# A change to a kernel

A Trainium2 kernel in raw Bass. Each change is traced through the code before it is run; then its result is given, and at the end why.

## The inputs

From the reference program:

~~~python
kernel_name = 'mk_sandwich_d2_jaxref_r8_330f76'
~~~

The reference program's inputs, by name, type and shape:

~~~text
L0_attn_hidden_states: float32 [8, 256, 256]
L0_attn_W_qkv: float32 [8192, 256]
L0_attn_W_z: float32 [4096, 256]
L0_attn_W_a: float32 [32, 256]
L0_attn_W_b: float32 [32, 256]
L0_attn_conv_w: float32 [8192, 4]
L0_attn_A_log: float32 [32]
L0_attn_dt_bias: float32 [32]
L0_attn_norm_w: float32 [128]
L0_attn_W_out: float32 [256, 4096]
L0_ffn_gate_w: float32 [16, 256]
L0_ffn_w_gate: float32 [16, 256, 176]
L0_ffn_w_up: float32 [16, 256, 176]
L0_ffn_w_down: float32 [16, 176, 256]
L0_ffn_sw_gate: float32 [256, 352]
L0_ffn_sw_up: float32 [256, 352]
L0_ffn_sw_down: float32 [352, 256]
L1_attn_Wq: float32 [256, 2048]
L1_attn_Wk: float32 [256, 512]
L1_attn_Wv: float32 [256, 512]
L1_attn_Wo: float32 [2048, 256]
L1_attn_pol_dir: float32 [16]
L1_attn_pol_WA: float32 [256, 32]
L1_attn_pol_WB: float32 [256, 32]
L1_attn_pol_gate: float32 [16]
L1_attn_gtp_gamma: float32 [16]
L1_ffn_lut: float32 [16]
L1_ffn_gate_idx: int32 [688, 256]
L1_ffn_up_idx: int32 [688, 256]
L1_ffn_down_idx: int32 [256, 688]
~~~

## The kernel

This version passes the check below. Parts that the changes do not touch are left out, as marked.

~~~python
from contextlib import ExitStack
import numpy as np
import concourse.bass as bass
from concourse import mybir
ALU = mybir.AluOpType
ACT = mybir.ActivationFunctionType
AX = mybir.AxisListType
F32 = mybir.dt.float32
I32 = mybir.dt.int32
U32 = mybir.dt.uint32
P = 128
B, S, H = 8, 256, 256
TOK = B * S
NT = TOK // P
KT = H // P
LN_EPS = 1e-5
HV, HK, DK = 32, 16, 128
TAPS = 4
NF = 4
LEVELS = 5
DELTA_EPS = 1e-6
STEPS = HK * B
def wait(eng, sem, value):
    if isinstance(value, int) and value <= 0:
        return
    eng.wait_ge(sem, value)
# ... lines 27 to 80 left out
def normalise(nc, c, tag, src, first=False, last=None):
    with ExitStack() as stack:
# ... lines 83 to 116 left out
        def _(vec):
# ... lines 118 to 122 left out
            def statistics(of, mv, var):
# ... lines 124 to 129 left out
                nc.vector.tensor_scalar(var[:, :], mv[:, :, 1], LN_EPS, None, ALU.add).then_inc(var_ready, 1)
# ... lines 131 to 145 left out
            if last is None:
                statistics(c.x, mv_x, var_x)
                vec.wait_ge(rstd_ready, 1 if first else 2)
                for t in range(NT):
                    nc.vector.tensor_scalar(xn[:, t, :], c.x[:, t, :], mv_x[:, t, 0:1], rstd_x[:, t:t + 1],
                                            ALU.subtract, ALU.mult).then_inc(xn_ready, 1)
        if last is None:
            @block.tensor
            def _(pe):
                for u in range(NT // 2):
# ... lines 156 to 158 left out
                    for k in range(KT):
                        for i in range(2):
                            ins = nc.tensor.transpose(pt[u % 4][:, (2 * k + i) * P:(2 * k + i + 1) * P],
                                                      xn[:, 2 * u + i, k * P:(k + 1) * P], c.ident[:, :])
                    ins.then_inc(turned, 1)
            @block.scalar
            def _(act):
                for u in range(NT // 2):
                    act.wait_ge(turned, u + 1)
                    nc.scalar.activation(c.xnT[:, :, u * S:(u + 1) * S],
                                         pt[u % 4][:, :].rearrange("p (k t) -> p k t", k=KT),
                                         ACT.Copy).then_inc(copied, 1)
        inner.close()
        m.clear()
def delta_gates(nc, c, w_ab, a_log, dt_bias, g_dram):
    with ExitStack() as stack:
# ... lines 175 to 185 left out
        th = m.sb("g_th", [P, NT, HV])
# ... lines 187 to 196 left out
        def _(sp):
            sp.dma_start(wab[:, :, :], w_ab).then_inc(loaded, 16)
            sp.dma_start(dtb[:, :], dt_bias[None, :].to_broadcast([P, HV])).then_inc(loaded, 16)
            sp.dma_start(alog[:, :], a_log[None, :].to_broadcast([P, HV])).then_inc(loaded, 16)
# ... lines 201 to 204 left out
        def _(pe):
# ... lines 206 to 219 left out
            for t in range(NT):
                ins = nc.tensor.transpose(pgT[t // 4][:, (t % 4) * P:(t % 4 + 1) * P], c.G[:, t, :], c.ident[:, :])
# ... lines 222 to 224 left out
        def _(vec):
# ... lines 226 to 232 left out
            for i in range(2):
                vec.wait_ge(projected, i + 1)
                half = slice(8 * i, 8 * i + 8)
                done(nc.vector.tensor_tensor(u[:, half, :], pab[i][:, :, 0:HV],
                                             dtb[:, None, :].to_broadcast([P, 8, HV]), ALU.add))
                done(nc.vector.tensor_copy(c.beta[:, half, :], pab[i][:, :, HV:2 * HV]))
            done(nc.vector.scalar_tensor_tensor(out=mn[:, :, :], in0=u[:, :, :], scalar=-1.0, in1=u[:, :, :],
                                                op0=ALU.mult, op1=ALU.min))
            vec.wait_ge(act_done, 4)
            done(nc.vector.scalar_tensor_tensor(out=sp_[:, :, :], in0=u[:, :, :], scalar=0.0, in1=ln[:, :, :],
                                                op0=ALU.max, op1=ALU.add))
            nc.vector.scalar_tensor_tensor(out=g[:, :, :], in0=sp_[:, :, :], scalar=-1.0,
                                           in1=ea[:, None, :].to_broadcast([P, NT, HV]),
                                           op0=ALU.mult, op1=ALU.mult).then_inc(g_ready, 1)
            done(nc.vector.tensor_scalar(c.beta[:, :, :], th[:, :, :], 0.5, 0.5, ALU.mult, ALU.add))
# ... lines 248 to 253 left out
        def _(act):
# ... lines 255 to 260 left out
            nc.scalar.activation(th[:, :, :], c.beta[:, :, :], ACT.Tanh, scale=0.5).then_inc(act_done, 1)
        inner.close()
        m.clear()
def delta_rule(nc, c, w_qkv, w_z, conv_w, w_out, norm_w, g_dram, steps=STEPS):
    EPS_Q = DELTA_EPS * 4.0 * DK
    with ExitStack() as stack:
        m = Memory(nc, stack)
        wp = m.sb("wp", [P, KT, NF, P])
        wz = m.sb("wz", [P, KT, 2 * P])
        cw = m.sb("cw", [P, HK, NF, TAPS])
# ... lines 271 to 276 left out
        cv = m.sb("cv", [P, NF, S])
        th = m.sb("th", [P, NF, S])
        s2 = m.sb("s2", [P, NF, S])
# ... lines 280 to 285 left out
        sc = m.sb("sc", [P, 2, 2])
# ... lines 287 to 290 left out
        dec = m.sb("dec", [P, 2, 3 * P])
        up = [m.sb(f"up_{u}", [P, 8, 2, P]) for u in range(2)]
        dg = [x[:, 0:2, :, :].rearrange("p n h t -> p (n h) t") for x in up]
        cm = m.sb("cm", [P, LEVELS, 4, P])
        RT = [m.sb(f"RT_{u}", [P, 2, 4, P]) for u in range(2)]
        R, T = [x[:, 0] for x in RT], [x[:, 1] for x in RT]
        seed = m.sb("seed", [P, 4, P])
        cwj = m.sb("cwj", [P, NF, TAPS])
        W = m.sb("W", [P, 4, P])
# ... lines 300 to 310 left out
        X0, X1, X2, X3 = (m.ps(f"dx{i}") for i in range(4))
        LV = [m.ps("dLVA"), m.ps("dLVB")]
        TL = [m.ps("dTLA"), m.ps("dTLB")]
        names = ("w_loaded wz_loaded wo_loaded misc_loaded xb_loaded grow_loaded "
                 "qkv_done z_done ssum_done vt_done gram_done s1_done tr_done s64_done r64_done "
                 "z0_done a21_done z1_done o_done ogT_done out_done "
                 "tap_done conv_done thqk_done thv_done silu_done sq_done thz_done zs_done ns_done rk_done "
                 "sc_done kn_done cols_done arg_done dec_done up_done dg_done r1_done t1_done r_done cm_done "
                 "w_done tr_copied s64_copied r64_copied V_done z0_copied v1_done z1_copied oss_done "
# ... lines 320 to 332 left out
        def _(sp):
# ... lines 334 to 337 left out
            def load_decays(j):
                h0, t0 = fixed(2 * head(j)), fixed(seq(j) * S)
                wait(sp, s["arg_done"], 2 * j)
                sp.dma_start(grow[:, :, :], g_dram[None, bass.ds(h0, 2), bass.ds(t0, S)]
                             .to_broadcast([P, 2, S])).then_inc(s["grow_loaded"], 16)
# ... lines 343 to 361 left out
        def _(pe):
            mm, tr = nc.tensor.matmul, nc.tensor.transpose
            def project(j):
                pe.wait_ge(s["w_loaded"], 16 * (head(j) + 1))
                for bank, f0 in ((X0, 0), (X1, 2)):
# ... lines 367 to 370 left out
                    for f in (f0, f0 + 1):
                        for k in range(KT):
                            ins = mm(bank[:, (f - f0) * S:(f - f0 + 1) * S], wp[:, k, f, :],
                                     c.xnT[:, k, bass.ds(seq(j) * S, S)], start=(k == 0), stop=(k == KT - 1))
                    ins.then_inc(s["qkv_done"], 1)
            def project_z(j, n):
                t, k = n // KT, n % KT
                if n == 0:
                    pe.wait_ge(s["wz_loaded"], 16 * (head(j) + 1))
                    pe.wait_ge(s["xb_loaded"], 16 * (j + 1))
                    wait(pe, s["zs_done"], j)
                ins = mm(X2[:, t * S:(t + 1) * S], xb[:, k, t * P:(t + 1) * P], wz[:, k, :],
                         start=(k == 0), stop=(k == KT - 1))
                if n == 3:
# ... lines 385 to 391 stand in the diff
                                 start=True, stop=True)
                ins.then_inc(s["ssum_done"], 1)
            def turn_v(j):
                pe.wait_ge(s["silu_done"], 2 * (j + 1))
                for t in range(2):
                    for h in range(2):
# ... lines 398 to 406 stand in the diff
                pe.wait_ge(s["og_done"], j + 1)
                for i in range(4):
                    ins = tr(X3[:, i * P:(i + 1) * P], og[:, i, :], c.ident[:, :])
                ins.then_inc(s["ogT_done"], 1)
            def project_out(j, n):
                t, h = n // 2, n % 2
                if n == 0:
                    pe.wait_ge(s["wo_loaded"], 16 * (head(j) + 1))
                    pe.wait_ge(s["ogT_copied"], j + 1)
                ins = mm(X3[:, t * S:(t + 1) * S], ogT[:, 2 * t + h, :], wo[:, h, :],
                         start=(h == 0), stop=(h == 1))
                if n == 3:
                    ins.then_inc(s["out_done"], 1)
            def join(j, u, l, a):
                pe.wait_ge(s["cm_done"], LEVELS * j + l + 1)
                if l == 0:
                    pe.wait_ge(s["t1_done"], j + 1)
                wait(pe, s["tr_copied"], 2 * (LEVELS * j + l - 1) + a + 1)
                for i in (2 * a, 2 * a + 1):
                    ins = mm(LV[a][:, (i % 2) * P:(i % 2 + 1) * P], cm[:, l, i, :], T[u][:, i, :],
                             start=True, stop=True)
                ins.then_inc(s["s1_done"], 1)
            def grow_inverse(j, u, l, a):
                pe.wait_ge(s["w_done"], 2 * (LEVELS * j + l) + a + 1)
                if l:
                    pe.wait_ge(s["r_done"], 2 * ((LEVELS - 1) * j + l - 1) + a + 1)
                for i in (2 * a, 2 * a + 1):
                    o = (i % 2) * P
                    ins = mm(LV[a][:, 2 * P + o:3 * P + o], R[u][:, i, :], W[:, i, :], start=True, stop=True)
                    if l == LEVELS - 1:
                        ins = mm(LV[a][:, o:o + P], W[:, i, :], R[u][:, i, :], start=True, stop=True)
                ins.then_inc(s["tr_done"], 1)
            def join64(j, u, front):
                pe.wait_ge(s["tr_copied"], 2 * LEVELS * (j + 1))
                if front:
                    pe.wait_ge(s["up_done"], 4 * (j + 2))
                for i in range(4):
                    ins = mm(TL[0][64:P, i * 64:(i + 1) * 64], dg[u][:, i, 64:P], T[u][:, i, 0:64],
                             start=True, stop=True)
                ins.then_inc(s["s64_done"], 1)
            def corner64(j, u):
                pe.wait_ge(s["s64_copied"], j + 1)
                for i in range(4):
                    ins = mm(TL[1][0:64, i * 64:(i + 1) * 64], s64[:, i, :], R[u][:, i, 64:P],
                             start=True, stop=True)
                ins.then_inc(s["r64_done"], 1)
            def solve0(j, u):
                pe.wait_ge(s["r64_copied"], j + 1)
                for h in range(2):
                    ins = mm(TL[0][:, h * P:(h + 1) * P], R[u][:, h, :], V[u][:, 0, h, :], start=True, stop=True)
                ins.then_inc(s["z0_done"], 1)
            def carry(j, u):
                pe.wait_ge(s["z0_copied"], j + 1)
                for h in range(2):
                    ins = mm(TL[1][:, h * P:(h + 1) * P], up[u][:, 2, h, :], Z0[:, h, :], start=True, stop=True)
                ins.then_inc(s["a21_done"], 1)
            def solve1(j, u):
                pe.wait_ge(s["v1_done"], j + 1)
                for h in range(2):
                    ins = mm(TL[0][:, h * P:(h + 1) * P], R[u][:, 2 + h, :], V1[:, h, :], start=True, stop=True)
                ins.then_inc(s["z1_done"], 1)
            def output_of_0(j, u):
                wait(pe, s["acc_done"], j)
                for t in range(2):
                    for h in range(2):
                        mm(X3[:, (2 * t + h) * P:(2 * t + h + 1) * P], up[u][:, 4 + 2 * t, h, :], Z0[:, h, :],
                           start=(t == 0 and h == 0), stop=(t == 0), skip_group_check=True)
            def output_of_1(j, u):
                pe.wait_ge(s["z1_copied"], j + 1)
                for h in range(2):
                    ins = mm(X3[:, (2 + h) * P:(3 + h) * P], up[u][:, 3, h, :], Z1[:, h, :],
                             start=False, stop=True, skip_group_check=True)
                ins.then_inc(s["o_done"], 1)
            def body(j, u):
                front, levels, tail, out = parts(j)
                v = 1 - u
                if front:
# ... lines 484 to 486 left out
                if tail:
                    join64(j - 1, v, levels)
                if levels:
                    join(j, u, 0, 0)
                if out:
                    project_out(j - 2, 0)
                if levels:
                    join(j, u, 0, 1)
                if tail:
                    corner64(j - 1, v)
                if levels:
                    grow_inverse(j, u, 0, 0)
                if out:
# ... lines 500 to 557 stand in the diff
            pe.wait_ge(s["misc_loaded"], 32)
# ... lines 559 to 565 stand in the diff
                body(2 * q + 1, 1)
                body(2 * q + 2, 0)
            for j in range(steps - 1, steps + 2):
                body(j, j % 2)
        @block.scalar
        def _(act):
            f = nc.scalar.activation
            def last_tap(j):
                act.wait_ge(s["misc_loaded"], 32)
                for i in range(NF):
                    act.wait_ge(s["qkv_done"], 2 * j + i // 2 + 1)
                    if i == 0:
                        wait(act, s["silu_done"], 2 * j)
                        wait(act, s["thv_done"], j)
                    bank = (X0, X1)[i // 2]
                    f(cv[:, i, :], bank[:, (i % 2) * S:(i % 2 + 1) * S], ACT.Copy,
                      scale=cwj[:, i, TAPS - 1:TAPS]).then_inc(s["tap_done"], 1)
            def load_taps(j):
                wait(act, s["conv_done"], 12 * j)
                act.wait_ge(s["misc_loaded"], 32)
                f(cwj[:, :, :], cw[:, head(j), :, :], ACT.Copy).then_inc(s["cols_done"], 1)
# ... lines 587 to 589 left out
            def tanh_z(j):
                act.wait_ge(s["z_done"], j + 1)
                wait(act, s["zs_done"], j)
                f(thz[:, :, :], X2[:, :].rearrange("p (t n) -> p t n", t=2), ACT.Tanh, scale=0.5)\
                    .then_inc(s["thz_done"], 1)
            def copy_ogT(j):
# ... lines 596 to 613 stand in the diff
                f(sq[:, :, :], s2[:, 0:2, :], ACT.Square).then_inc(s["sq_done"], 1)
            def decays(j):
                act.wait_ge(s["arg_done"], 2 * (j + 1))
                act.wait_ge(s["halves"], 2 * (j + 1))
                wait(act, s["up_done"], 4 * j)
                for t, (lo, hi) in enumerate(((0, S), (S, 3 * P))):
                    for h in range(2):
                        f(dec[:, h, lo:hi], arg[:, h, lo:hi], ACT.Exp, bias=gcol[:, t, h:h + 1])\
                            .then_inc(s["dec_done"], 1)
            def copy_V(j, u):
# ... lines 624 to 627 left out
                for t in range(2):
                    f(V[u][:, t, :, :], X1[:, t * S:(t + 1) * S].rearrange("p (h d) -> p h d", h=2), ACT.Copy,
                      scale=kn[:, t:t + 1]).then_inc(s["V_done"], 1)
            def copy_z(j, bank, done, to, copied):
                act.wait_ge(s[done], j + 1)
                f(to[:, :, :], bank[:, 0:S].rearrange("p (h d) -> p h d", h=2), ACT.Copy).then_inc(s[copied], 1)
            def copy64(j):
                act.wait_ge(s["s64_done"], j + 1)
                f(s64[64:P, :, :], TL[0][64:P, 0:S].rearrange("p (i t) -> p i t", i=4), ACT.Copy)\
                    .then_inc(s["s64_copied"], 1)
            def corner64(j, u):
                act.wait_ge(s["r64_done"], j + 1)
                f(R[u][0:64, :, 64:P], TL[1][0:64, 0:S].rearrange("p (i t) -> p i t", i=4), ACT.Copy, scale=-1.0)\
# ... lines 641 to 647 left out
            def body(j, u):
                front, levels, tail, out = parts(j)
                if front:
                    load_taps(j + 1)
                    last_tap(j + 1)
                if out:
                    copy_ogT(j - 2)
                if tail:
# ... lines 656 to 691 stand in the diff
            for j in range(3):
                body(j, j % 2)
            with act.Fori(1, steps // 2 - 1) as q:
                body(2 * q + 1, 1)
                body(2 * q + 2, 0)
# ... lines 697 to 699 left out
        def _(vec):
            stt = nc.vector.scalar_tensor_tensor
            def seed_inverse(j, u):
                vec.wait_ge(s["tmp_done"], j + 1)
                wait(vec, s["z1_done"], j - 1)
                nc.vector.tensor_tensor(R[u], seed[:, :, :], c.ident[:, None, :].to_broadcast([P, 4, P]), ALU.add)\
                    .then_inc(s["r1_done"], 1)
# ... lines 707 to 718 stand in the diff
                wait(vec, s["ogT_done"], j)
                for i in range(4):
# ... lines 721 to 732 stand in the diff
                rows = c.y[:, bass.ds(2 * seq(j), 2), :]
                nc.vector.tensor_tensor(rows, rows, X3[:, :].rearrange("p (t n) -> p t n", t=2), ALU.add)\
                    .then_inc(s["acc_done"], 1)
            def silu_z(j):
# ... lines 737 to 751 stand in the diff
                    in1=cv[:, 2 * n:2 * n + 2, :], op0=ALU.add, op1=ALU.mult).then_inc(s["silu_done"], 1)
            def columns(j):
                wait(vec, s["sc_done"], j)
                wait(vec, s["dec_done"], 4 * j)
                tiles, heads = bass.ds(2 * seq(j), 2), bass.ds(2 * head(j), 2)
                nc.vector.tensor_scalar(gcol[:, :, :], c.G[:, tiles, heads], -1.0, None, ALU.mult)\
                    .then_inc(s["halves"], 1)
                nc.vector.tensor_copy(bcol[:, :, :], c.beta[:, tiles, heads]).then_inc(s["halves"], 1)
            def norms(j):
                vec.wait_ge(s["ssum_done"], j + 1)
                wait(vec, s["kn_done"], j)
                wait(vec, s["nq_done"], j)
                nc.vector.tensor_scalar(ns[:, :], X0[:, 0:4], 4.0 * DELTA_EPS ** 2, None, ALU.max)\
                    .then_inc(s["ns_done"], 1)
                vec.wait_ge(s["ns_done"], j + 1)
                vec.wait_ge(s["halves"], 2 * (j + 1))
                nc.vector.reciprocal(rk[:, :], ns[:, 0:2]).then_inc(s["rk_done"], 1)
                vec.wait_ge(s["rk_done"], j + 1)
                wait(vec, s["up_done"], 4 * j)
                nc.vector.tensor_tensor(sc[:, :, :], bcol[:, :, :], rk[:, :, None].to_broadcast([P, 2, 2]), ALU.mult)\
                    .then_inc(s["sc_done"], 1)
            def second_tile(j, u):
# ... lines 774 to 794 stand in the diff
                wait(vec, s["rs_done"], j)
                stt(out=orr[:, :].rearrange("p (t h) -> p t h", t=2), in0=oss[:, :].rearrange("p (t h) -> p t h", t=2),
                    scalar=4.0 / DK, in1=nq[u][:, :, None].to_broadcast([P, 2, 2]),
                    op0=ALU.mult, op1=ALU.add).then_inc(s["orr_done"], 1)
            def q_guard(j, u):
                vec.wait_ge(s["ns_done"], j + 1)
                wait(vec, s["orr_done"], j - 1)
                nc.vector.tensor_scalar(nq[u][:, :], ns[:, 2:4], 4.0 * EPS_Q, None, ALU.mult).then_inc(s["nq_done"], 1)
            def body(j, u):
                front, levels, tail, out = parts(j)
# ... lines 805 to 868 stand in the diff
                body(2 * q + 1, 1)
                body(2 * q + 2, 0)
            for j in range(steps - 1, steps + 2):
                body(j, j % 2)
        @block.gpsimd
        def _(pool):
            tt = nc.gpsimd.tensor_tensor
            def exponents(j):
                pool.wait_ge(s["grow_loaded"], 16 * (j + 1))
                wait(pool, s["dec_done"], 4 * j)
                tt(arg[:, :, 0:S], grow[:, :, :], c.cut[:, None, :].to_broadcast([P, 2, S]), ALU.add)\
                    .then_inc(s["arg_done"], 1)
                tt(arg[:, :, S:3 * P], grow[:, :, P:S], c.cut[:, None, 0:P].to_broadcast([P, 2, P]), ALU.add)\
                    .then_inc(s["arg_done"], 1)
            def joining_blocks(j, u):
                pool.wait_ge(s["up_done"], 4 * (j + 1))
                wait(pool, s["r1_done"], j)
                tt(seed[:, :, :], dg[u], c.level[:, 0:1, :].to_broadcast([P, 4, P]), ALU.mult)\
                    .then_inc(s["tmp_done"], 1)
                for l in range(LEVELS):
                    wait(pool, s["s1_done"], 2 * LEVELS * (j - 1) + 2 * l + 2)
                    tt(cm[:, l, :, :], dg[u], c.level[:, l + 1:l + 2, :].to_broadcast([P, 4, P]), ALU.mult)\
# ... lines 891 to 902 left out
            def body(j, u):
                front, levels, tail, out = parts(j)
                if levels:
                    joining_blocks(j, u)
                if front:
                    exponents(j + 1)
                    key_norm(j + 1)
                if tail:
# ... lines 911 to 923 left out
NCH = TOK // CH
class FeedForward:
    def __init__(self, m, tag, xnT, gate, up, down, inner, y, banks):
        self.tag, self.xnT, self.gate, self.up, self.down, self.y = tag, xnT, gate, up, down, y
# ... lines 928 to 930 left out
        self.th = m.sb(tag + "th", [P, 2, CH])
# ... lines 932 to 935 left out
    def tensor(self, nc, pe, c):
        for i, (lo, rows) in enumerate(self.tiles):
            t = c * self.n + i
            wait(pe, self.hid_done, t - 2)
            for w, bank in ((self.gate, self.pairs[i % 3][0]), (self.up, self.pairs[i % 3][1])):
                for k in range(KT):
                    ins = nc.tensor.matmul(bank[0:rows, :], w[:, k, lo:lo + rows],
# ... lines 943 to 953 left out
    def scalar(self, nc, act, c):
        for i, (lo, rows) in enumerate(self.tiles):
# ... lines 956 to 958 left out
            nc.scalar.activation(self.th[0:rows, i % 2, :], self.pairs[i % 3][0][0:rows, :], ACT.Tanh, scale=0.5)\
                .then_inc(self.tanh_done, 1)
        for half in range(2):
            act.wait_ge(self.out_done, 2 * c + half + 1)
            nc.scalar.activation(self.y[:, bass.ds(4 * c + 2 * half, 2), :],
                                 self.out[half][:, :].rearrange("p (t n) -> p t n", t=2), ACT.Copy)\
                .then_inc(self.out_copied, 1)
    def vector(self, nc, vec, c):
        stt = nc.vector.scalar_tensor_tensor
        for i, (lo, rows) in enumerate(self.tiles):
            t = c * self.n + i
            gate, up = self.pairs[i % 3]
# ... lines 971 to 973 left out
            stt(out=g, in0=self.th[0:rows, i % 2, :], scalar=1.0, in1=gate[0:rows, :], op0=ALU.add, op1=ALU.mult)\
# ... lines 975 to 978 left out
            stt(out=self.hid[0:rows, i, :], in0=g, scalar=0.5, in1=up[0:rows, :], op0=ALU.mult, op1=ALU.mult)\
                .then_inc(self.hid_done, 1)
E, TOPK, I_E, I_S, CAP = 16, 4, 176, 352, 128
IR = I_E - P
NS = (I_S + P - 1) // P
def experts(nc, c, gate_w, w_gate, w_up, w_down, sw_gate, sw_up, sw_down, rows_dram, out_dram):
    NSLOT = E * CAP
    with ExitStack() as stack:
# ... lines 987 to 1006 left out
        before = m.sb("before", [P, NT, E])
# ... lines 1008 to 1020 left out
        th = m.sb("th_e", [P, 2, 2, P])
# ... lines 1022 to 1094 left out
        def _(pe):
# ... lines 1096 to 1106 left out
            def turn(e, u):
                pe.wait_ge(rows_loaded[u], 16 * round_of(e, u))
                wait(pe, s["turned_copied"], e - 1)
                for k in range(KT):
                    ins = tr(XT[u][:, k * P:(k + 1) * P], xe[:, u, k * P:(k + 1) * P], c.ident[:, :])
# ... lines 1112 to 1153 left out
        def _(act):
# ... lines 1155 to 1159 left out
            def first(e, u):
# ... lines 1161 to 1166 left out
                f(th[:, u, 0, :], GU[u][:, 0:P], ACT.Tanh, scale=0.5).then_inc(s["tanh_done"], 1)
                f(th[0:IR, u, 1, :], GU[u][0:IR, P:2 * P], ACT.Tanh, scale=0.5).then_inc(s["tanh_done"], 1)
            def second(e, u):
                act.wait_ge(s["outer_done"], e + 1)
                wait(act, stored[u], 16 * (round_of(e, u) - 1))
                f(eo[:, u, :], EO[u][:, 0:H], ACT.Copy).then_inc(s["outer_copied"], 1)
                to = out_dram[e * CAP:(e + 1) * CAP, :] if isinstance(e, int) else out_dram[bass.ds(e * CAP, CAP), :]
                act.wait_ge(s["outer_copied"], e + 1)
                act.dma_start(to, eo[:, u, :]).then_inc(stored[u], 16)
# ... lines 1176 to 1190 left out
        def _(vec):
            stt, tt, ts = nc.vector.scalar_tensor_tensor, nc.vector.tensor_tensor, nc.vector.tensor_scalar
# ... lines 1193 to 1210 left out
            tt(score[:, :, :], ex[:, :, :], over(rc, E), ALU.mult).then_inc(s["combined"], 1)
# ... lines 1212 to 1223 left out
            tt(wgt[:, :, :], top[:, :, 0:TOPK], over(rc, TOPK), ALU.mult).then_inc(s["combined"], 1)
# ... lines 1225 to 1246 left out
            ts(slot_i[:, :, :], slot[:, :, :], float(NSLOT), None, ALU.add).then_inc(s["slots_ready"], 1)
            ff.vector(nc, vec, 0)
            ff.vector(nc, vec, 1)
            def gate(e, u):
                for i, rows in enumerate((P, IR)):
# ... lines 1252 to 1254 left out
                    stt(out=ga[0:rows, u, i, :], in0=th[0:rows, u, i, :], scalar=1.0,
                        in1=GU[u][0:rows, i * P:(i + 1) * P], op0=ALU.add, op1=ALU.mult).then_inc(s["gated_done"], 1)
# ... lines 1257 to 1272 left out
            for t0 in range(0, NT, 4):
                vec.wait_ge(gathered[t0 // 4], 16 * TOPK * 4)
                for k in range(TOPK):
                    for t in range(t0, t0 + 4):
                        if k:
                            vec.wait_ge(s["combined"], n_c - 3)
                        stt(out=c.y[:, t, :], in0=got[:, t, k, :], scalar=wgt[:, t, k:k + 1], in1=c.y[:, t, :],
                            op0=ALU.mult, op1=ALU.add).then_inc(s["combined"], 1)
# ... lines 1281 to 1285 left out
QG = HQ // HKV
# ... lines 1287 to 1290 left out
SC = P + S
FAR = -1e30
ASTEPS = HKV * B
def attention_bias(nc, c, wa, wb, pol_dir, pol_gate, gtp):
    with ExitStack() as stack:
# ... lines 1296 to 1300 left out
        cut = m.sb("later", [P, SC])
# ... lines 1302 to 1309 left out
        def _(sp):
            for i, w in enumerate((wa, wb)):
                sp.dma_start(wab[:, :, i, :], w.rearrange("(k p) r -> p k r", p=P)).then_inc(loaded, 16)
            for to, src in ((pd, pol_dir), (gt, gtp), (pg, pol_gate)):
                sp.dma_start(to[:, :], src[None, :].to_broadcast([P, HQ])).then_inc(loaded, 16)
# ... lines 1315 to 1343 left out
        def _(act):
# ... lines 1345 to 1349 left out
            f(tg[:, :], pg[:, :], ACT.Tanh, scale=0.5).then_inc(act_done, 1)
            for b in range(B):
                act.wait_ge(products, b + 1)
                f(c.mt[:, b, :], banks[b % 4][:, 0:SC], ACT.Tanh, scale=0.5).then_inc(act_done, 1)
        @block.vector
        def _(vec):
            stt, ts = nc.vector.scalar_tensor_tensor, nc.vector.tensor_scalar
# ... lines 1357 to 1364 left out
            for i in range(2 * NCH):
                vec.wait_ge(projected, i + 1)
                to = (at, bt)[i // NCH]
# ... lines 1368 to 1385 left out
def softmax_attention(nc, c, w_att, wo_att, rope):
    with ExitStack() as stack:
# ... lines 1388 to 1396 left out
        sc = m.sb("sc_att", [P, QG, SC])
# ... lines 1398 to 1516 left out
        def _(act):
# ... lines 1518 to 1524 left out
            def copy_turned(j, h):
                act.wait_ge(s["turned"], 4 * j + h + 1)
                wait(act, s["pv_done"], 4 * j - 3 + h)
                f(pT[:, h, :], SH[h][:, 0:SC], ACT.Copy).then_inc(s["pT_copied"], 1)
            def copy_output(j, h):
                act.wait_ge(s["pv_done"], 4 * j + h + 1)
                wait(act, s["out_done"], j)
                f(oT[:, h, :], SH[h][:, 0:S], ACT.Copy).then_inc(s["oT_copied"], 1)
# ... lines 1533 to 1557 left out
        def _(vec):
            stt, tt, ts = nc.vector.scalar_tensor_tensor, nc.vector.tensor_tensor, nc.vector.tensor_scalar
            def rotate(j):
                for i, (bank, lo, n, o) in enumerate(((KV, QG, 1, 2), (QA, 0, 2, 0), (QB, 2, 2, 0))):
# ... lines 1562 to 1566 left out
                    for a, b in ((0, 64), (64, 0)):
                        tt(ms[a:a + 64, lo:lo + n, :], src[b:b + 64], tab[b:b + 64, o + 1:o + 2, :]
                           .to_broadcast([64, n, S]), ALU.mult).then_inc(s["multiplied"], 1)
            def bias(j):
                for h in range(QG):
                    wait(vec, s["exp_done"], 8 * (j - 1) + 2 * h + 2)
                    n = QG * head(j) + h
                    stt(out=sc[:, h, :], in0=c.mt[:, bass.ds(seq(j), 1), :][:, 0, :], scalar=c.gh[:, bass.ds(n, 1)],
                        in1=c.nb[:, bass.ds(n, 1), :][:, 0, :], op0=ALU.mult, op1=ALU.add).then_inc(s["biased"], 1)
            def maxima(j, h):
                vec.wait_ge(s["scores_done"], 4 * j + h + 1)
                vec.wait_ge(s["biased"], 4 * j + h + 1)
                tt(sc[:, h, :], SH[h][:, 0:SC], sc[:, h, :], ALU.add).then_inc(s["added"], 1)
# ... lines 1580 to 1585 left out
                ts(nm[:, h, :], mx[:, h, :], -1.0, None, ALU.mult).then_inc(s["neg_done"], 1)
            def scale(j, h):
# ... lines 1588 to 1591 left out
                for t, (lo, hi) in enumerate(((0, P), (P, SC))):
                    ts(pr[:, h, lo:hi], pr[:, h, lo:hi], rc[:, h, t:t + 1], None, ALU.mult).then_inc(s["scaled"], 1)
            def add_output(j):
# ... lines 1595 to 1597 left out
                tt(rows, OUT[:, :].rearrange("p (t n) -> p t n", t=2), rows, ALU.add).then_inc(s["y_added"], 1)
# ... lines 1599 to 1618 left out
LUT, INNER = 16, 688
NI = (INNER + P - 1) // P
NCOL = KT * INNER * 2 + NI * H
def table_feed_forward(nc, c, lut, index):
    with ExitStack() as stack:
# ... lines 1624 to 1631 left out
        up = w[:, KT * INNER:2 * KT * INNER].rearrange("p (k i) -> p k i", k=KT)
# ... lines 1633 to 1639 left out
        def _(sp):
            sp.dma_start(table[:, :], lut[None, :].to_broadcast([P, LUT])).then_inc(loaded, 16)
            sp.dma_start(ix[:, :], index).then_inc(loaded, 16)
        @block.vector
        def _(vec):
# ... lines 1645 to 1648 left out
            for i in range(NCHUNK):
                cols = slice(i * 536, (i + 1) * 536)
                for k in range(LUT):
                    wait(vec, summed, n - 3)
                    out = w[:, cols] if k == 0 else hit[:, n % 4, :]
                    nc.vector.tensor_scalar(out, ixf[:, cols], float(k), table[:, k:k + 1],
                                            ALU.is_equal, ALU.mult).then_inc(hits, 1)
# ... lines 1656 to 1660 left out
        def _(pool):
            n = 0
            for i in range(NCHUNK):
                cols = slice(i * 536, (i + 1) * 536)
                for k in range(LUT):
# ... lines 1666 to 1669 left out
                    else:
                        nc.gpsimd.tensor_tensor(w[:, cols], w[:, cols], hit[:, n % 4, :], ALU.add).then_inc(summed, 1)
# ... lines 1672 to 1687 left out
    c.ident = m.sb("ident", [P, P])
# ... lines 1689 to 1691 left out
    c.cut = m.sb("cut", [P, S])
# ... lines 1693 to 1783 left out
~~~

## The check

Each version is built for the chip and then run in the instruction-level simulator with its race detector on. The run must end, and the outputs must be finite and agree with the reference within bounds. A version can fail by a data race, a semaphore race, a deadlock, NaN or inf, wrong values, a read of memory that it has not written, or a refusal by the build. The simulator fills memory that was never written with NaN and refuses most reads of bytes that still belong to an earlier tile.

## Change 1, to the kernel above

~~~diff
--- before.py
+++ after.py
@@ -385,7 +385,7 @@
                     ins.then_inc(s["z_done"], 1)
             def square_sums(j):
                 pe.wait_ge(s["sq_done"], j + 1)
-                pe.wait_ge(s["conv_done"], 12 * (j + 1))
+                pe.wait_ge(s["conv_done"], 12 * j + 6)
                 for i in range(2):
                     for t in range(2):
                         ins = mm(X0[:, 2 * i + t:2 * i + t + 1], sq[:, i, t * P:(t + 1) * P], c.ones[:, 0:1],
@@ -398,9 +398,10 @@
                         ins = tr(X1[:, (2 * t + h) * P:(2 * t + h + 1) * P], s2[:, 2 + h, t * P:(t + 1) * P],
                                  c.ident[:, :])
                 ins.then_inc(s["vt_done"], 1)
-            def gram(j):
+            def gram0(j):
                 wait(pe, s["v1_done"], j - 1)
                 mm(TL[1][:, :], s2[:, 0, 0:P], s2[:, 0:2, :], start=True, stop=True).then_inc(s["gram_done"], 1)
+            def gram1(j):
                 wait(pe, s["z1_copied"], j - 1)
                 mm(TL[0][:, 0:S], s2[:, 0, P:S], s2[:, 0:2, P:S], start=True, stop=True).then_inc(s["gram_done"], 1)
             def turn_output(j):
@@ -500,58 +501,64 @@
                     project_out(j - 2, 1)
                 if levels:
                     grow_inverse(j, u, 0, 1)
+                if out:
+                    project_out(j - 2, 2)
+                if levels:
                     join(j, u, 1, 0)
                 if tail:
                     solve0(j - 1, v)
                 if levels:
                     join(j, u, 1, 1)
                 if out:
-                    project_out(j - 2, 2)
+                    project_out(j - 2, 3)
                 if levels:
                     grow_inverse(j, u, 1, 0)
-                if out:
-                    project_out(j - 2, 3)
+                if tail:
+                    project_z(j - 1, 0)
                 if levels:
                     grow_inverse(j, u, 1, 1)
+                if tail:
+                    carry(j - 1, v)
+                if levels:
                     join(j, u, 2, 0)
                 if tail:
-                    carry(j - 1, v)
+                    project_z(j - 1, 1)
                 if levels:
                     join(j, u, 2, 1)
                 if tail:
-                    project_z(j - 1, 0)
+                    project_z(j - 1, 2)
                 if levels:
                     grow_inverse(j, u, 2, 0)
                 if tail:
-                    project_z(j - 1, 1)
+                    solve1(j - 1, v)
                 if levels:
                     grow_inverse(j, u, 2, 1)
+                if tail:
+                    project_z(j - 1, 3)
+                if levels:
                     join(j, u, 3, 0)
-                if tail:
-                    solve1(j - 1, v)
+                if front:
+                    square_sums(j + 1)
                 if levels:
                     join(j, u, 3, 1)
                 if tail:
-                    project_z(j - 1, 2)
+                    output_of_0(j - 1, v)
                 if levels:
                     grow_inverse(j, u, 3, 0)
                 if tail:
-                    output_of_0(j - 1, v)
+                    output_of_1(j - 1, v)
                 if levels:
                     grow_inverse(j, u, 3, 1)
-                if tail:
-                    project_z(j - 1, 3)
+                if front:
+                    gram0(j + 1)
                 if levels:
                     join(j, u, 4, 0)
                 if front:
-                    square_sums(j + 1)
+                    gram1(j + 1)
+                if levels:
+                    join(j, u, 4, 1)
+                if front:
                     turn_v(j + 1)
-                if levels:
-                    join(j, u, 4, 1)
-                if tail:
-                    output_of_1(j - 1, v)
-                if front:
-                    gram(j + 1)
                 if levels:
                     grow_inverse(j, u, 4, 0)
                     grow_inverse(j, u, 4, 1)
@@ -559,7 +566,8 @@
             project(0)
             square_sums(0)
             turn_v(0)
-            gram(0)
+            gram0(0)
+            gram1(0)
             for j in range(3):
                 body(j, j % 2)
             with pe.Fori(1, steps // 2 - 1) as q:
@@ -596,18 +604,17 @@
                 act.wait_ge(s["ogT_done"], j + 1)
                 f(ogT[:, :, :], X3[:, :].rearrange("p (i t) -> p i t", i=4), ACT.Copy, scale=nw[:, 0:1])\
                     .then_inc(s["ogT_copied"], 1)
-            def copy_level(j, u, l):
+            def copy_level(j, u, l, a):
                 x0 = 0 if l == LEVELS - 1 else 1
-                for a in range(2):
-                    act.wait_ge(s["tr_done"], 2 * (LEVELS * j + l) + a + 1)
-                    f(RT[u][:, x0:2, 2 * a:2 * a + 2, :],
-                      LV[a][:, x0 * S:].rearrange("p (x i t) -> p x i t", x=2 - x0, i=2),
-                      ACT.Copy).then_inc(s["tr_copied"], 1)
-            def tanh_qkv(j):
-                act.wait_ge(s["conv_done"], 12 * j + 12)
+                act.wait_ge(s["tr_done"], 2 * (LEVELS * j + l) + a + 1)
+                f(RT[u][:, x0:2, 2 * a:2 * a + 2, :],
+                  LV[a][:, x0 * S:].rearrange("p (x i t) -> p x i t", x=2 - x0, i=2),
+                  ACT.Copy).then_inc(s["tr_copied"], 1)
+            def tanh_qkv(j, n):
+                act.wait_ge(s["conv_done"], 12 * j + 6 * n + 6)
                 wait(act, s["silu_done"], 2 * j)
-                f(th[:, 0:2, :], cv[:, 0:2, :], ACT.Tanh, scale=0.5).then_inc(s["thqk_done"], 1)
-                f(th[:, 2:4, :], cv[:, 2:4, :], ACT.Tanh, scale=0.5).then_inc(s["thv_done"], 1)
+                f(th[:, 2 * n:2 * n + 2, :], cv[:, 2 * n:2 * n + 2, :], ACT.Tanh, scale=0.5)\
+                    .then_inc(s[("thqk_done", "thv_done")[n]], 1)
             def squares(j):
                 act.wait_ge(s["silu_done"], 2 * j + 1)
                 wait(act, s["ssum_done"], j)
@@ -656,36 +663,46 @@
                     copy64(j - 1)
                     corner64(j - 1, 1 - u)
                 if levels:
-                    copy_level(j, u, 0)
+                    copy_level(j, u, 0, 0)
+                    copy_level(j, u, 0, 1)
                 if tail:
                     copy_z(j - 1, TL[0], "z0_done", Z0, "z0_copied")
-                if levels:
-                    copy_level(j, u, 1)
-                    copy_level(j, u, 2)
-                if front:
-                    tanh_qkv(j + 1)
+                if front:
+                    tanh_qkv(j + 1, 0)
+                if levels:
+                    copy_level(j, u, 1, 0)
+                    copy_level(j, u, 1, 1)
+                    copy_level(j, u, 2, 0)
                 if tail:
                     copy_z(j - 1, TL[0], "z1_done", Z1, "z1_copied")
                 if levels:
-                    copy_level(j, u, 3)
+                    copy_level(j, u, 2, 1)
                 if front:
                     squares(j + 1)
                 if tail:
                     tanh_z(j - 1)
                 if tail and levels:
                     load_tokens(j)
+                if levels:
+                    copy_level(j, u, 3, 0)
+                if front:
+                    tanh_qkv(j + 1, 1)
+                if levels:
+                    copy_level(j, u, 3, 1)
                 if front:
                     decays(j + 1)
                 if tail:
                     output_squares(j - 1)
                 if levels:
-                    copy_level(j, u, 4)
+                    copy_level(j, u, 4, 0)
+                    copy_level(j, u, 4, 1)
                 if front:
                     copy_V(j + 1, 1 - u)
             load_tokens(0)
             load_taps(0)
             last_tap(0)
-            tanh_qkv(0)
+            tanh_qkv(0, 0)
+            tanh_qkv(0, 1)
             squares(0)
             decays(0)
             copy_V(0, 0)
@@ -707,12 +724,11 @@
                 vec.wait_ge(s["r1_done"], j + 1)
                 nc.vector.transpose(T[u].rearrange("p i t -> p (i t)"), R[u].rearrange("p i t -> p (i t)"))\
                     .then_inc(s["t1_done"], 1)
-            def turn_level(j, u, l):
-                for a in range(2):
-                    vec.wait_ge(s["tr_copied"], 2 * (LEVELS * j + l) + a + 1)
-                    nc.vector.transpose(R[u][:, 2 * a:2 * a + 2, :].rearrange("p i t -> p (i t)"),
-                                        T[u][:, 2 * a:2 * a + 2, :].rearrange("p i t -> p (i t)"))\
-                        .then_inc(s["r_done"], 1)
+            def turn_level(j, u, l, a):
+                vec.wait_ge(s["tr_copied"], 2 * (LEVELS * j + l) + a + 1)
+                nc.vector.transpose(R[u][:, 2 * a:2 * a + 2, :].rearrange("p i t -> p (i t)"),
+                                    T[u][:, 2 * a:2 * a + 2, :].rearrange("p i t -> p (i t)"))\
+                    .then_inc(s["r_done"], 1)
             def gate_output(j):
                 vec.wait_ge(s["rs_done"], j + 1)
                 vec.wait_ge(s["zs_done"], j + 1)
@@ -721,12 +737,11 @@
                     ins = stt(out=og[:, i, :], in0=X3[:, i * P:(i + 1) * P], scalar=rs[:, i:i + 1],
                               in1=zs[:, i // 2, (i % 2) * P:(i % 2 + 1) * P], op0=ALU.mult, op1=ALU.mult)
                 ins.then_inc(s["og_done"], 1)
-            def w_of_level(j, l):
-                for a in range(2):
-                    vec.wait_ge(s["s1_done"], 2 * (LEVELS * j + l) + a + 1)
-                    nc.vector.tensor_tensor(W[:, 2 * a:2 * a + 2, :], c.ident[:, None, :].to_broadcast([P, 2, P]),
-                                            LV[a][:, 0:S].rearrange("p (i t) -> p i t", i=2), ALU.subtract)\
-                        .then_inc(s["w_done"], 1)
+            def w_of_level(j, l, a):
+                vec.wait_ge(s["s1_done"], 2 * (LEVELS * j + l) + a + 1)
+                nc.vector.tensor_tensor(W[:, 2 * a:2 * a + 2, :], c.ident[:, None, :].to_broadcast([P, 2, P]),
+                                        LV[a][:, 0:S].rearrange("p (i t) -> p i t", i=2), ALU.subtract)\
+                    .then_inc(s["w_done"], 1)
             def accumulate(j):
                 vec.wait_ge(s["out_done"], j + 1)
                 wait(vec, s["acc_done"], j)
@@ -737,15 +752,14 @@
                 vec.wait_ge(s["thz_done"], j + 1)
                 stt(out=zs[:, :, :], in0=thz[:, :, :], scalar=1.0, in1=X2[:, :].rearrange("p (t n) -> p t n", t=2),
                     op0=ALU.add, op1=ALU.mult).then_inc(s["zs_done"], 1)
-            def other_taps(j, which):
-                vec.wait_ge(s["tap_done"], 4 * (j + 1))
-                for n in which:
-                    shift, i = n // NF + 1, n % NF
-                    wait(vec, s["conv_done"], 12 * j + n - NF + 1)
-                    bank = (X0, X1)[i // 2]
-                    stt(out=cv[:, i, shift:S], in0=bank[:, (i % 2) * S:(i % 2 + 1) * S - shift],
-                        scalar=cwj[:, i, TAPS - 1 - shift:TAPS - shift], in1=cv[:, i, shift:S],
-                        op0=ALU.mult, op1=ALU.add).then_inc(s["conv_done"], 1)
+            def other_tap(j, n):
+                bank, shift, i = (X0, X1)[n // 6], n % 6 // 2 + 1, n // 6 * 2 + n % 2
+                vec.wait_ge(s["tap_done"], 4 * j + 2 * (n // 6) + 2)
+                if n % 6 >= 2:
+                    vec.wait_ge(s["conv_done"], 12 * j + n - 1)
+                stt(out=cv[:, i, shift:S], in0=bank[:, (i % 2) * S:(i % 2 + 1) * S - shift],
+                    scalar=cwj[:, i, TAPS - 1 - shift:TAPS - shift], in1=cv[:, i, shift:S],
+                    op0=ALU.mult, op1=ALU.add).then_inc(s["conv_done"], 1)
             def silu_qkv(j, n):
                 vec.wait_ge(s[("thqk_done", "thv_done")[n]], j + 1)
                 stt(out=s2[:, 2 * n:2 * n + 2, :], in0=th[:, 2 * n:2 * n + 2, :], scalar=1.0,
@@ -774,21 +788,20 @@
                 vec.wait_ge(s["a21_done"], j + 1)
                 nc.vector.tensor_tensor(V1[:, :, :], V[u][:, 1, :, :], TL[1][:, 0:S].rearrange("p (h d) -> p h d", h=2),
                                         ALU.subtract).then_inc(s["v1_done"], 1)
-            def scale_gram(j, u):
+            def scale_gram(j, u, tile, h):
                 wait(vec, s["o_done"], j - 1)
                 wait(vec, s["cm_done"], LEVELS * (j - 1))
                 vec.wait_ge(s["dec_done"], 4 * (j + 1))
                 vec.wait_ge(s["sc_done"], j + 1)
-                for bank, tile, n in ((TL[1], 0, 2), (TL[0], 1, 1)):
-                    vec.wait_ge(s["gram_done"], 2 * j + tile + 1)
-                    for h in range(2):
-                        to = up[u][:, 0:8:2, h, :] if tile == 0 else up[u][:, 1:5:2, h, :]
-                        d = dec[:, h, 0:S] if tile == 0 else dec[:, h, S:3 * P]
-                        stt(out=to.rearrange("p (x n) t -> p x n t", x=2),
-                            in0=bank[:, 0:2 * n * P].rearrange("p (x n t) -> p x n t", x=2, n=n),
-                            scalar=sc[:, tile, h:h + 1],
-                            in1=d.rearrange("p (n t) -> p n t", n=n)[:, None, :, :].to_broadcast([P, 2, n, P]),
-                            op0=ALU.mult, op1=ALU.mult).then_inc(s["up_done"], 1)
+                vec.wait_ge(s["gram_done"], 2 * j + tile + 1)
+                n = 2 - tile
+                to = up[u][:, 0:8:2, h, :] if tile == 0 else up[u][:, 1:5:2, h, :]
+                bank, d = (TL[1], dec[:, h, 0:S]) if tile == 0 else (TL[0], dec[:, h, S:3 * P])
+                stt(out=to.rearrange("p (x n) t -> p x n t", x=2),
+                    in0=bank[:, 0:2 * n * P].rearrange("p (x n t) -> p x n t", x=2, n=n),
+                    scalar=sc[:, tile, h:h + 1],
+                    in1=d.rearrange("p (n t) -> p n t", n=n)[:, None, :, :].to_broadcast([P, 2, n, P]),
+                    op0=ALU.mult, op1=ALU.mult).then_inc(s["up_done"], 1)
             def root_mean_square(j, u):
                 vec.wait_ge(s["oss_done"], 4 * (j + 1))
                 vec.wait_ge(s["nq_done"], j + 1)
@@ -805,64 +818,103 @@
                 v = 1 - u
                 if levels:
                     seed_inverse(j, u)
-                    w_of_level(j, 0)
-                if front:
-                    other_taps(j + 1, range(0, 2))
-                if levels:
-                    turn_level(j, u, 0)
-                if front:
-                    other_taps(j + 1, range(2, 4))
-                if levels:
-                    w_of_level(j, 1)
-                if front:
-                    other_taps(j + 1, range(4, 6))
-                if levels:
-                    turn_level(j, u, 1)
-                if front:
-                    other_taps(j + 1, range(6, 8))
+                if front:
+                    other_tap(j + 1, 0)
+                    other_tap(j + 1, 1)
+                if levels:
+                    w_of_level(j, 0, 0)
+                if front:
+                    other_tap(j + 1, 2)
+                if levels:
+                    w_of_level(j, 0, 1)
+                if front:
+                    other_tap(j + 1, 3)
+                if levels:
+                    turn_level(j, u, 0, 0)
+                if front:
+                    other_tap(j + 1, 4)
+                if levels:
+                    turn_level(j, u, 0, 1)
+                if front:
+                    other_tap(j + 1, 5)
+                if levels:
+                    w_of_level(j, 1, 0)
+                if front:
+                    other_tap(j + 1, 6)
+                if levels:
+                    w_of_level(j, 1, 1)
+                if front:
+                    other_tap(j + 1, 7)
+                if levels:
+                    turn_level(j, u, 1, 0)
+                if front:
+                    other_tap(j + 1, 8)
+                if levels:
+                    turn_level(j, u, 1, 1)
+                if front:
+                    other_tap(j + 1, 9)
+                if levels:
+                    w_of_level(j, 2, 0)
+                if tail:
+                    second_tile(j - 1, v)
+                if levels:
+                    w_of_level(j, 2, 1)
+                if front:
+                    silu_qkv(j + 1, 0)
+                if levels:
+                    turn_level(j, u, 2, 0)
+                if front:
+                    other_tap(j + 1, 10)
+                if levels:
+                    turn_level(j, u, 2, 1)
+                if front:
+                    other_tap(j + 1, 11)
                 if out:
                     accumulate(j - 2)
                 if levels:
-                    w_of_level(j, 2)
-                if tail:
-                    second_tile(j - 1, v)
-                if front:
-                    other_taps(j + 1, range(8, 10))
-                if levels:
-                    turn_level(j, u, 2)
-                if front:
-                    other_taps(j + 1, range(10, 12))
-                if levels:
-                    w_of_level(j, 3)
-                if front:
-                    silu_qkv(j + 1, 0)
-                if levels:
-                    turn_level(j, u, 3)
+                    w_of_level(j, 3, 0)
+                if front:
+                    columns(j + 1)
+                if levels:
+                    w_of_level(j, 3, 1)
+                if front:
+                    norms(j + 1)
+                if levels:
+                    turn_level(j, u, 3, 0)
                 if front:
                     silu_qkv(j + 1, 1)
-                    columns(j + 1)
-                if levels:
-                    w_of_level(j, 4)
-                if front:
-                    norms(j + 1)
+                if levels:
+                    turn_level(j, u, 3, 1)
+                if tail:
+                    silu_z(j - 1)
+                if levels:
+                    w_of_level(j, 4, 0)
+                if front:
+                    scale_gram(j + 1, v, 0, 0)
+                if levels:
+                    w_of_level(j, 4, 1)
+                if front:
+                    scale_gram(j + 1, v, 0, 1)
+                    scale_gram(j + 1, v, 1, 0)
+                    scale_gram(j + 1, v, 1, 1)
                 if tail:
                     root_mean_square(j - 1, v)
                 if front:
                     q_guard(j + 1, v)
-                    scale_gram(j + 1, v)
-                if tail:
-                    silu_z(j - 1)
+                if tail:
                     gate_output(j - 1)
             nc.vector.memset(c.y[:, :, :], 0.0).then_inc(s["zeroed"], 1)
             nc.vector.memset(s64[0:64, :, :], 0.0).then_inc(s["zeroed"], 1)
             vec.wait_ge(s["zeroed"], 2)
-            other_taps(0, range(12))
+            for n in range(12):
+                other_tap(0, n)
             columns(0)
             silu_qkv(0, 0)
             silu_qkv(0, 1)
             norms(0)
             q_guard(0, 0)
-            scale_gram(0, 0)
+            for n in range(4):
+                scale_gram(0, 0, n // 2, n % 2)
             for j in range(3):
                 body(j, j % 2)
             with vec.Fori(1, steps // 2 - 1) as q:
~~~

### Trace

1. Hunks in order.
   - PE `square_sums`: the `conv_done` wait drops from 12(j+1) to 12j+6; it writes X0.
   - PE `gram` splits into `gram0` (TL[1]) and `gram1` (TL[0]).
   - PE `body`: project_out (X3), project_z (X2), carry/solve1 (TL), output_of_0/1 (X3), square_sums, grams and turn_v (X1) move.
   - PE prologue: calls `gram0(0)`, `gram1(0)`.
   - ACT `copy_level` takes `a`; `tanh_qkv` takes `n`, waiting 12j+6n+6.
   - ACT `body` is reordered; its prologue calls `tanh_qkv(0, 0)`, `tanh_qkv(0, 1)`.
   - DVE `turn_level` and `w_of_level` take `a`.
   - DVE `other_taps` becomes `other_tap` with a new numbering on X0, X1, cv.
   - DVE `scale_gram` takes `tile, h`; it writes `up`.
   - DVE `body` and prologue are reordered.

2. Tap numbering. `bank, shift, i = (X0, X1)[n // 6], n % 6 // 2 + 1, n // 6 * 2 + n % 2`. n=0,1: X0, shift 1, i=0,1. n=2,3: shift 2. n=4,5: shift 3. n=6..11: the same on X1 with i=2,3. All twelve (i, shift) pairs occur once. Does tap n see tap n-2, which wrote the same `cv[:, i]`? Tap n-2 brings conv_done to 12j+n-1, exactly the wait used when n%6>=2. Taps 0, 1, 6 and 7 follow `last_tap`, with waits 4j+2 and 4j+4; ACT increments tap_done in i order, so 4j+2 means i=0,1 finished. The column (i%2)*S matches the bank.

3. Bank conflict on X0/X1? While DVE reads X0 for taps 0..5, ACT may read X1 for i=2,3: different banks. DVE touches X1 only after tap_done 4j+4, when ACT's reads are over. `square_sums` writes X0 after conv_done 12j+6, when all six X0 taps are complete, while taps 10 and 11 may still be in X1. That is a different bank again.

4. `tanh_qkv(j, 0)` waits 12j+6 and reads cv 0:2, finished by taps 0..5; `(j, 1)` waits 12j+12. `th` is protected by `wait(act, s["silu_done"], 2 * j)`. `last_tap` overwrites cv only after silu_done 2j. The increments remain thqk_done and thv_done, one each per step.

5. The grams now precede `turn_v`, whose silu_done wait used to precede them. Who orders `s2[:, 0:2]` for them? `square_sums(j+1)` earlier on PE waits sq_done j+2; ACT's `squares` ran after silu_done 2(j+1)+1, so s2 0:2 is complete. In the reverse direction, does DVE's later write of s2 2:4 wait for turn_v? Previously gram_done implied turn_v. Now turn_v(j+1) comes after the grams, but the join of body j+1 is later on PE, matmuls complete in program order, and DVE waits that s1_done in `w_of_level(j+1,0,0)`, well before `silu_qkv(j+2,1)`. In the prologue turn_v(0) still precedes the grams.

6. TL banks. `gram0(j+1)` writes all of TL[1] after v1_done j, so second_tile(j-1) has read carry's result; the r64 copy was awaited by solve0. `gram1(j+1)` waits z1_copied j, so the z1 copy from TL[0] is over. In body 0 these waits are void, but TL's readers are the scale_gram(0) instructions. PE's join waits cm_done, which Pool gives after up_done 4, which covers them. The next join64 waits up_done 4(j+2) when another gram is held there.

7. `scale_gram`. With tile 0, n=2, columns 0:512 of TL[1] go to up indices 0,2,4,6; tile 1, n=1, columns 0:256 of TL[0] go to 1,3. Shapes agree with `x=2`. There are four increments per step as before. `o_done` j covers readers of up[v] from step j-1, and cm_done 5j covers Pool's `dg`.

8. X3. In body j, po0..po3 run in order; po2's start clears the bank's bits only after the first group is finished. `output_of_0(j-1)` waits acc_done j-1, which accumulate(j-2) gives; DVE places that before w(3,0). Then output_of_1 follows with only LV work between, so no X3 start intervenes and the accumulation keeps its bits. X2 keeps order 0,1,2,3, with start at k=0.

9. LV. join(l+1,a) waits tr_copied of (l,a); grow_inverse(l,a) waits w_done(l,a), so neither ACT nor DVE is reading LV[a] when PE writes. The per-half calls retain a=0 then a=1 on every engine, so counts 2(5j+l)+a+1 hold, and r_done has 8 per step for levels 0..3.

10. Deadlock, steady body. ACT reaches z0's copy after cl(0,1); PE's solve0 needs only cl(0,0) and r64_copied. `tanh_qkv(·,0)` needs tap 5, behind turn(0,1), which needs cl(0,1), already issued. cl(1,0) needs w(1,0), after tap 5. DVE's second_tile after w(2,0) needs carry, placed before join(2,0) on PE. silu 0 needs thqk, already past. turn(2,0) needs cl(2,0), from gi(2,0), which needs w(2,0). solve1 needs second_tile, earlier on DVE; ACT's z1 copy sits after cl(2,0), and solve1 after gi(2,0). All advance.

11. Second half. `squares` after cl(2,1) needs silu 0. `square_sums` before join(3,1) therefore gets sq_done. `output_of_0` needs acc, before w(3,0). norms after w(3,1) needs square_sums, earlier on PE than join(3,1). tanh_z needs project_z 3, before join(3,0). cl(3,0) needs gi(3,0), after output_of_0. silu 1 needs `tanh_qkv(·,1)` after cl(3,0), and tap 11 is past. output_of_1 needs z1_copied, past. turn_v after join(4,1) needs silu 1, before w(4,0) on DVE. decays need columns and Pool's arg, past. sg00 before w(4,1) needs gram0 and decays, neither behind w(4,1). output_squares needs o_done and comes before cl(4,0). No cycle appears.

12. End bodies. With front false, body steps-1 has only levels, tail and out; body steps runs solve0, carry, solve1, outputs with second_tile and both copies in that order; the last only turns, copies and projects the output and accumulates. The printed queues agree. SP's body and lines 367-370 are left out; they and the semaphore meanings they wait on are untouched.

13. Moved `silu_z`: zs was last read by gate_output(j-2), whose og_done PE's turn_output(j-2) waits for before out_done j-1, and accumulate(j-2), ahead of silu_z(j-1) on DVE, waits that out_done; gate_output(j-1) waits zs_done j. `columns` still waits sc_done and dec_done. `q_guard` stays after root_mean_square and still waits orr_done j. No new operand kind arises: same engines and memories.

14. Weighing: no fault was found. The riskiest new access is the grams' read of `s2[:, 0:2]` ahead of turn_v, closed by `pe.wait_ge(s["sq_done"], j + 1)` in square_sums through ACT's silu_done wait; second is X0's earlier overwrite, closed by the 12j+6 wait under the new numbering. The residual risk lies in the left-out SP and Pool waits. The forecast is a pass.

Verdict before the run: it passes the check (chance of passing: 88 in 100).

### Result

The version passed the check.

## Why change 1 passed

A near version deadlocked:

~~~text
DeadlockException: Deadlock detected!
simulate(): machine quiescent with 22 timeline(s) still parked — deadlock:
  core 0 I-1930: parked on SemWait { wait: SyncWait { sync_type: semaphore, id: 132, ant_name: Some("d_tr_done"), wait_mode: sem_ge_imm, wait_value: Some(19), wait_reg: None }, receive_overhead_ns: 8 }
  core 0 I-2650: parked on SemWait { wait: SyncWait { sync_type: semaphore, id: 171, ant_name: Some("d_orr_done"), wait_mode: sem_ge_imm, wait_value: Some(1), wait_reg: None }, receive_overhead_ns: 7 }
[cut]
~~~

From that version to this one:

~~~diff
--- before.py
+++ after.py
@@ -880,5 +880,4 @@
                 if front:
                     norms(j + 1)
-                    q_guard(j + 1, v)
                 if levels:
                     turn_level(j, u, 3, 0)
@@ -901,4 +900,7 @@
                 if tail:
                     root_mean_square(j - 1, v)
+                if front:
+                    q_guard(j + 1, v)
+                if tail:
                     gate_output(j - 1)
             nc.vector.memset(c.y[:, :, :], 0.0).then_inc(s["zeroed"], 1)
~~~

The place most easily broken is the Vector queue's order between `root_mean_square(j - 1, v)` and `q_guard(j + 1, v)`. `q_guard` contains `wait(vec, s["orr_done"], j - 1)`. Called for j+1, it needs `orr_done` at j, and the j-th increment comes from `root_mean_square(j - 1, v)` on the same queue. The rule is in the code: a queue that waits in order for an increment issued later on itself can never continue. The passing version places the guard after that increment.

The near version called the guard right after `norms(j + 1)`. In body 0 the wait is for 0 and `wait` returns. In body 1, `q_guard(2, 0)` waits for 1, which is the message's `d_orr_done` wait with value 1. The increment it needs stands further down the blocked queue.

The other wait shown, `d_tr_done` at 19, is `copy_level` with j=1, l=4, a=0: 2*(5*1+4)+0+1. Its `grow_inverse` needs `w_of_level(1, 4, 0)`, which also stands behind the blocked guard. That wait is a consequence, so the pair is read off the values; the message names no cycle.

The order also protects `nq[u]`: `root_mean_square(j - 1, v)` reads the buffer that `q_guard(j + 1, v)` overwrites.

The trace in hindsight. Step 13 decided it for the near fault: "`q_guard` stays after root_mean_square and still waits orr_done j". That is correct, since the call is for j+1. It was closed in one line, and steps 10 and 11, which search for cycles, do not list this wait.

The recounted values hold: the tap mapping in step 2, four `up_done` increments per step in step 7, eight `r_done` per step in step 9.

Step 12 rests on `parts`, which is left out, so its account of the last bodies is an inference. Step 14 names the unseen SP and Pool waits as the remaining doubt; the pass settles these for the simulator, not for a chip (not run).

To carry over. When calls on one in-order queue are reordered, evaluate each moved call's wait at the first step where it is above zero, and check that the increment meeting it is not issued later on the same queue.
